# A change to a kernel

A Trainium2 kernel in raw Bass. Each change is traced through the code before it is run; then its result is given, and at the end why.

## The inputs

From the reference program:

~~~python
kernel_name = 'mk_gnn_resnorm_d4_gnn_r32_1eed57'
~~~

The reference program's inputs, by name, type and shape:

~~~text
x: float32 [50000, 128]
src: int32 [100000]
dst: int32 [100000]
L0_gnn_W1: float32 [128, 256]
L0_gnn_b1: float32 [256]
L0_gnn_W2: float32 [256, 128]
L0_gnn_b2: float32 [128]
L1_gnn_ws0: float32 [128, 256]
L1_gnn_wn0: float32 [128, 256]
L1_gnn_b0: float32 [256]
L1_gnn_ws1: float32 [256, 256]
L1_gnn_wn1: float32 [256, 256]
L1_gnn_b1: float32 [256]
L1_gnn_ws2: float32 [256, 128]
L1_gnn_wn2: float32 [256, 128]
L1_gnn_b2: float32 [128]
L2_gnn_W_msg: float32 [128, 128]
L2_gnn_b_msg: float32 [128]
L2_gnn_W_att: float32 [256, 1]
L2_gnn_b_att: float32 [1]
L2_gnn_W_ih: float32 [384, 128]
L2_gnn_b_ih: float32 [384]
L2_gnn_W_hh: float32 [384, 128]
L2_gnn_b_hh: float32 [384]
L2_gnn_gamma: float32 [128]
L2_gnn_beta: float32 [128]
L3_gnn_W_neigh: float32 [128, 128]
L3_gnn_b_neigh: float32 [128]
L3_gnn_W_self: float32 [128, 128]
L3_gnn_b_self: float32 [128]
~~~

## The kernel

This version passes the check below. Parts that the changes do not touch are left out, as marked.

~~~python
import math
from contextlib import ExitStack
import concourse.bass as bass
from concourse import mybir
F32 = mybir.dt.float32
F32R = mybir.dt.float32r
BF16 = mybir.dt.bfloat16
I32 = mybir.dt.int32
U32 = mybir.dt.uint32
ALU = mybir.AluOpType
ACT = mybir.ActivationFunctionType
AX_X = mybir.AxisListType.X
P = 128
# ... lines 14 to 16 left out
EDGES = 100000
BLK = 4
GRP = BLK * P
T = -(-NODES // GRP)
# ... lines 21 to 23 left out
SG = 4
SGN = SG * GRP
NSG = -(-T // SG)
KL = 5
K = 1 + SG * (KL - 1)
SLOTS = NSG * K
CELLS_ALL = NSG * SG * KL
BATCH = ((0, 5), (5, 9), (9, 13), (13, 17))
BATCHMAX = 5
SPARE = 80
EC = -(-EDGES // P)
TAIL = EDGES - (P - 1) * EC
FULL = EDGES // (P * P)
LEFT = EDGES - FULL * P * P
LEAD = 4
CW = 800
PER = GRP // P * 2
COLS = CW // PER
OFFS = 6
# ... lines 43 to 55 stand in the diff
PADV = 2000000
MW = D + 4
KEEP = 4
# ... lines 59 to 68 left out
LOW = [window(kl)[0] for kl in range(KL)]
WIDE = [window(kl)[1] - window(kl)[0] for kl in range(KL)]
WMAX = max(SG * SPARE, max(WIDE))
# ... lines 72 to 77 left out
def is_first(t, slots=2):
    return isinstance(t, int) and t < slots
# ... lines 80 to 83 left out
PASSED = []
def first_slot(c):
# ... lines 86 to 95 stand in the diff
        self.t = d if j is None else j * unroll + d
        self.u = d % 2
# ... lines 98 to 129 left out
def build_program(nc, x, src, dst, w1, b1, w2, b2, ws0, wn0, sb0, ws1, wn1, sb1, ws2, wn2, sb2,
# ... lines 131 to 133 left out
    def sb(name, shape, dt=F32):
        return top.enter_context(nc.sbuf_tensor(name, shape, dt))
# ... lines 136 to 154 left out
    deg_d = dram("deg_d", (T, GRP))
    dinv_d = dram("dinv_d", (T, GRP))
# ... lines 157 to 163 stand in the diff
    selfinv_n = sb("selfinv_n", [P, T * BLK])
    iota = sb("iota", [P, GRP])
    ident = sb("ident", [P, P])
    own = sb("own", [P, 1])
# ... lines 168 to 174 stand in the diff
    bn_a = sb("bn_a", [P, 1])
    bn_c = sb("bn_c", [P, 1])
# ... lines 177 to 201 left out
    bank = [top.enter_context(nc.psum_tensor(f"bank{i}", [P, 512], F32)) for i in range(8)]
    class Phase:
# ... lines 204 to 211 left out
        def pair(self, name, shape, dt=F32, n=2):
            return [self.tile(f"{name}{u}", shape, dt) for u in range(n)]
        def sem(self, name):
            self.own_sems.append(nc.alloc_semaphore(f"{self.name}_{name}"))
            return self.own_sems[-1]
        def sems(self, name, n=2):
            return [self.sem(f"{name}{u}") for u in range(n)]
# ... lines 219 to 243 left out
    def sort_and_scale():
        with ExitStack() as ctx:
            ph = Phase(ctx, "so")
            tmp, sem = ph.tile, ph.sem
            BL = FULL + 1
            si, di, ni = (tmp(n, [P, BL, P], I32) for n in ("src_i", "dst_i", "next_i"))
# ... lines 250 to 252 left out
            seen, total = tmp("seen", [P, 5]), tmp("total", [P, 5])
            ones, zeros = tmp("ones", [P, P]), tmp("zeros", [P, 512], BF16)
            below, corner = tmp("below", [P, P]), tmp("corner", [P, P])
            idxi = tmp("iota_i", [P, GRP], I32)
# ... lines 257 to 270 stand in the diff
            base = tmp("base", [P, COLS + 1])
# ... lines 272 to 278 stand in the diff
            parts = [tmp(f"parts{u}", [P, P, PACK], BF16) for u in range(PARTS)]
            filled, node, near = (tmp(n, [P, CELLS_ALL]) for n in ("filled", "node", "near"))
            spare = tmp("spare", [P, NSG])
            lows_i = node[:, :].bitcast(I32)
# ... lines 283 to 295 stand in the diff
            parted, started, ready = sem("parted"), sem("started"), sem("ready")
            picked, moved, judged, judgement = sem("picked"), sem("moved"), sem("judged"), sem("judgement")
# ... lines 298 to 300 left out
            loaded, scaled, stored = ph.sems("loaded", AHEAD), sem("scaled"), ph.sems("stored", AHEAD)
# ... lines 302 to 307 left out
            def spread(small):
                return small[:, 0:COLS].rearrange("p (j o) -> p j o", o=1).broadcast_to([P, COLS, PER])
            def by_group(tile):
                return tile[:, :].rearrange("p (t b) -> p t b", b=BLK)
# ... lines 312 to 344 stand in the diff
                    if t == T - 1:
                        sp.dma_start(xin[t % AHEAD][0:LASTP],
                                     x[(T - 1) * GRP:NODES, :].rearrange("(p b) f -> p (b f)", b=BLK))\
                          .then_inc(loaded[t % AHEAD], 16)
                    else:
                        sp.dma_start(xin[t % AHEAD], group_of(x[0:(T - 1) * GRP, :], t))\
                          .then_inc(loaded[t % AHEAD], 16)
                sp.wait_ge(padded, 2)
                many = FULL * P * P
                rest = LEFT // P
                for tile, e, off in ((si, src, 0), (di, dst, 0), (ni, dst, 1)):
# ... lines 356 to 360 left out
                    sp.dma_start(tile[rest:rest + 1, FULL, 0:LEFT - rest * P - off],
                                 e[off + many + rest * P:EDGES].rearrange("(o p) -> o p", o=1)).then_inc(got, 16)
                for t in range(FRESH):
                    load_rows(t)
                sp.wait_ge(padded, 4)
                for to, what in loads:
                    sp.dma_start(to, what, allow_slow_non_contiguous=True).then_inc(weighted, 16)
                sp.wait_ge(freed, 1)
                for t in range(FRESH, FRESH + SPENT):
                    load_rows(t)
                for t in range(T):
                    if t == JUDGED_AT:
                        sp.wait_ge(freed, 2)
# ... lines 374 to 376 left out
                    sp.dma_start(group_of(t_x0[0:NPAD, :], t), xin[t % AHEAD])\
                      .then_inc(stored[t % AHEAD], 16)
                    if 0 <= t - 2 < T - AHEAD:
                        sp.wait_ge(stored[(t - 2) % AHEAD], (t - 2) // AHEAD * 16 + 16)
                        load_rows(t - 2 + AHEAD)
                sp.wait_ge(copied, 2)
                sp.dma_start(dinv_d, rows[0]).then_inc(kept_d, 16)
                sp.dma_start(inv_d, rows[1]).then_inc(kept_d, 16)
                sp.wait_ge(kept_d, 32)
                sp.wait_ge(weighted, 16 * len(loads))
# ... lines 387 to 393 stand in the diff
                pe.wait_ge(marked, 1)
                for n in range(BL):
                    last = pe.transpose(bank[2 + n // 4][:, n % 4 * P:(n % 4 + 1) * P], coded[:, n, :], ident[:, :])
# ... lines 397 to 401 left out
                pe.wait_ge(kept, 4)
                for n in range(2):
                    pe.matmul(bank[2 + n][:, :], zeros[:, 0:P], zeros[:, :], start=True, stop=False,
                              skip_group_check=True)
                pe.wait_ge(parted, 1)
                pe.matmul(bank[0][:, 0:COLS], ones[:, :], part[:, :], start=True, stop=True).then_inc(started, 1)
                def shift_piece(i):
                    pe.wait_ge(cummed, i + 1)
                    a, b = PIECES[i]
                    pe.matmul(bank[1][:, a:b], below[:, :], cum[:, a + 1:b + 1, BLK - 1], start=True, stop=False,
                              skip_group_check=True)
                    pe.matmul(bank[1][:, a:b], corner[:, :], cum[:, a:b, BLK - 1], start=False, stop=True,
                              skip_group_check=True).then_inc(shifted, 1)
                for n in range(ROUNDS):
# ... lines 416 to 418 left out
                    for c0 in range(n * PACK, min(n * PACK + PACK, EC)):
                        to, off = max(first_slot(c0), 0), first_slot(c0)
                        while to < min(off + OFFS, CELLS_ALL):
# ... lines 422 to 428 left out
                            to = upto
                        to, off = max(first_cell(c0), 0), first_cell(c0)
                        while to < min(off + CELLS, T * BLK):
# ... lines 432 to 437 left out
                            to = upto
                    last.then_inc(moved, 1)
                    for i in range(len(PIECES)):
                        if n == LAST_ROUND[i]:
                            shift_piece(i)
# ... lines 443 to 448 stand in the diff
                last.then_inc(flipped, 1)
# ... lines 450 to 457 stand in the diff
                    act.activation(root[:, a:b, :], root[:, a:b, :], ACT.Sqrt).then_inc(rooted, 1)
                take_root(0)
                for t in range(T):
                    for i, (a, b) in enumerate(PIECES):
                        if t == a:
                            act.wait_ge(inverted, i + 1)
                    act.wait_ge(loaded[t % AHEAD], t // AHEAD * 16 + 16)
                    for b in range(BLK):
                        f = slice(b * D, (b + 1) * D)
                        last = act.activation(xin[t % AHEAD][:, f], xin[t % AHEAD][:, f], ACT.Copy,
                                              scale=col(dinv_n, t * BLK + b))
# ... lines 469 to 473 left out
            def _(dve):
                steps = [0]
                def then(ins):
                    steps[0] += 1
                    ins.then_inc(chain, 1)
                    dve.wait_ge(chain, steps[0])
# ... lines 480 to 488 stand in the diff
                dve.memset(s_t[:, 0:LEAD], 0.0)
                dve.memset(start[:, :], 0.0)
# ... lines 491 to 508 stand in the diff
                then(dve.tensor_tensor(ends_, df_, nf_, ALU.not_equal))
# ... lines 510 to 527 stand in the diff
                dve.tensor_tensor(above[:, :], d[:, :], bound[:, :], ALU.is_ge)
                then(dve.tensor_copy(i1[:, :], d_t[:, :]))
                dve.wait_ge(started, 1)
                then(dve.tensor_copy(start[:, 1:COLS + 1], bank[0][:, 0:COLS]))
# ... lines 532 to 546 left out
                dve.tensor_scalar(i2[:, :], i1[:, :], 2, None, ALU.logical_shift_right)
                then(dve.tensor_tensor(b[:, :], b[:, :], over[:, :], ALU.mult))
                dve.tensor_scalar(i3[:, :], i1[:, :], BLK - 1, None, ALU.bitwise_and)
                then(dve.tensor_tensor(c[:, :], c[:, :], b[:, :], ALU.add))
# ... lines 551 to 557 stand in the diff
                dve.tensor_copy(a[:, :], i2[:, :])
                then(dve.tensor_scalar(i3[:, :], i3[:, :], P - 1, None, ALU.bitwise_and))
                dve.scalar_tensor_tensor(out=by_block(b), in0=by_block(above), scalar=float(KL),
# ... lines 561 to 566 left out
                then(dve.scalar_tensor_tensor(out=cell[:, :], in0=loop[:, :], scalar=FAR, in1=cell[:, :],
                                              op0=ALU.mult, op1=ALU.add))
                dve.wait_ge(kept, 4)
                then(dve.tensor_copy(i3[:, :], s_t[:, :]))
# ... lines 571 to 582 stand in the diff
                        .broadcast_to([P, n, m])
                def upward(n, m):
                    return iota[:, 0:m].rearrange("p (o i) -> p o i", o=1).broadcast_to([P, n, m])
                def lay_values(j):
                    if j >= 2:
                        dve.wait_ge(moved, (j - 1) * PIECE // PACK)
# ... lines 589 to 619 left out
                def invert_roots(i):
                    dve.wait_ge(rooted, i + 1)
                    t0, t1 = PIECES[i]
                    dve.reciprocal(by_group(dinv_n)[:, t0:t1, :], root[:, t0:t1, :]).then_inc(inverted, 1)
# ... lines 624 to 627 left out
                def judge_order():
# ... lines 629 to 634 left out
                    dve.memset(filled[:, 0:1], 0.0).then_inc(freed, 1)
                for n in range(ROUNDS):
# ... lines 637 to 643 left out
                    dve.tensor_tensor(parts[n % PARTS][:, :, 0:m],
                                      spot[:, LEAD + n * PACK:LEAD + n * PACK + m].rearrange("p (o c) -> p o c", o=1)
                                      .broadcast_to([P, P, m]), ramp[:, :, 0:m], ALU.is_equal).then_inc(picked, 1)
                    for i in range(len(PIECES) - 1):
# ... lines 648 to 651 left out
                        if n == LAST_ROUND[i] + (3 if i < 3 else 4):
# ... lines 653 to 665 stand in the diff
                                             in1=v[:, :, 2], op0=ALU.mult, op1=ALU.add)
# ... lines 667 to 705 left out
                dve.tensor_copy(general[:, :], total[:, 0:1])
# ... lines 707 to 716 stand in the diff
                dve.tensor_tensor(brz_c[:, :], bih_c[:, 0:2], bhh_c[:, 0:2], ALU.add)
                dve.tensor_tensor(b3_r[:, :, :], b3_r[:, :, :], b3b_r[:, :, :], ALU.add)
                then(dve.scalar_tensor_tensor(out=wsx_s[:, :], in0=wn_s[:, :], scalar=own[:, 0:1],
# ... lines 720 to 722 left out
                for i in range(2):
                    dve.tensor_copy(rows[i], bank[2 + i][0:T, :]).then_inc(copied, 1)
    class EdgeRows:
        def __init__(self, ph, table, width, split=False):
            self.table, self.width = table, width
            self.rings = 1 if split else 2
            self.rows = ph.tile("rows", [P, K + 1 if split else 2 * K, width])
# ... lines 730 to 732 left out
            self.onehot = ph.tile("onehot", [P, K + 1, WMAX], F32R if split else F32)
            self.index = ph.pair("index", [P, BATCHMAX], U32, n=2 * SG)
            self.indexed = ph.sem("index_copied")
            self.gathered = ph.sems("rows_gathered", 2 * SG)
            self.split = ph.sem("rows_hi")
            self.ready = ph.sem("rows_ready")
            self.summed = ph.sem("rows_summed")
        def place(self, q, k):
            if k == 0:
                return 0 if q.e < SG else BATCH[0][1]
            return k if k < BATCH[0][1] else k + 1
# ... lines 744 to 748 left out
        def aim(self, dve, q):
            if not is_first(q.t, self.rings * SG):
                if self.halves:
                    dve.wait_ge(self.ready, q.t - 3)
                else:
                    dve.wait_ge(self.summed, q.t - (4 if q.r == 0 else 7))
# ... lines 755 to 769 left out
        def free(self, eng, q):
            if not is_first(q.t, SG):
                eng.wait_ge(self.summed, q.t - 3)
        def take_hi(self, act, q):
# ... lines 774 to 776 left out
            act.activation(self.hi[:, a:b, :], self.rows[:, a:b, :], ACT.Copy).then_inc(self.split, 1)
# ... lines 778 to 793 left out
        def on_vector(self, dve, stages, ahead=None):
            ahead = ahead or (3 if self.halves else 4)
            aim = [(0, lambda q: self.aim(dve, q))]
            rest = [(ahead + lag, stage) for lag, stage in stages]
            over_groups(dve, aim + rest if self.halves else rest + aim)
# ... lines 799 to 805 stand in the diff
                    sources = [(self.rows, self.row(q, k))]
                    if self.halves:
# ... lines 808 to 814 stand in the diff
    class LayerNorm:
# ... lines 816 to 851 left out
        def normalise(self, act, q, to, z):
            act.wait_ge(self.scaled, q.t + 1)
            for b in range(BLK):
                last = act.activation(to[:, b * D:(b + 1) * D], z[:, b * D:(b + 1) * D], ACT.Identity,
                                      bias=self.shift[q.u][:, b:b + 1], scale=self.rstd[q.u][:, b:b + 1])
            last.then_inc(self.applied, 1)
    class PairedLayerNorm:
# ... lines 859 to 889 left out
        def root(self, act, q):
            if q.u == 1:
                act.wait_ge(self.varied, q.n + 1)
                act.activation(self.std[q.r // 2][:, :], self.spread[q.r // 2][:, :], ACT.Sqrt,
                               bias=ln_eps[:, 0:1], scale=1.0 / D).then_inc(self.rooted, 1)
# ... lines 895 to 906 left out
        def normalise(self, act, q, to, z):
            act.wait_ge(self.scaled, q.n + 1)
            two = q.r // 2
            for b in range(BLK):
                i = q.u * BLK + b
                last = act.activation(to[:, b * D:(b + 1) * D], z[:, b * D:(b + 1) * D], ACT.Identity,
                                      bias=self.shift[two][:, i:i + 1], scale=self.rstd[two][:, i:i + 1])
            last.then_inc(self.applied, 1)
    def load(sp, q, to, what, loaded, free=None, slots=2):
        if free is not None and not (isinstance(q.t, int) and q.t < slots):
            wait_for(sp, free, q.t - (slots - 1))
        sp.dma_start(to, what).then_inc(loaded, 16)
    def store(sp, q, to, what, made, stored):
        wait_for(sp, made, q.t + 1)
        sp.dma_start(to, what).then_inc(stored[q.d % len(stored)], 16)
    def all_stored(sp, *stored):
        for sems in stored:
            for u, sem in enumerate(sems):
                sp.wait_ge(sem, 16 * ((T + len(sems) - 1 - u) // len(sems)))
    def own_group(table, t):
        return group_of(table, t + way["rows"])
    def kept_slab(kept, q):
        return kept[:, bass.ds(q.use(KEEP) * GRP, GRP)]
    def nodes(tile):
# ... lines 931 to 936 stand in the diff
        with ExitStack() as ctx:
            ph = Phase(ctx, "gs")
            row, spot = ph.tile("row", [P, SLOTS], I32), ph.tile("spot", [P, 1], I32)
            spot_f = ph.tile("spot_f", [P, 1])
            made, link = ph.sem("made"), ph.sem("link")
# ... lines 942 to 945 left out
            def _(pool):
                pool.iota(by_slot(row)[:, :, 0:1], pattern=[[0, NSG], [0, 1]], base=0, channel_multiplier=1)\
                    .then_inc(made, 1)
                pool.iota(by_slot(row)[:, :, 1:K], pattern=[[SGN, NSG], [P, K - 1]], base=0,
                          channel_multiplier=1).then_inc(made, 1)
                pool.iota(spot[:, :], pattern=[[0, 1]], base=0, channel_multiplier=1).then_inc(made, 1)
# ... lines 952 to 966 left out
    def general_sums(table, width, kind="rows"):
        JUNK = NPAD + P
        sums = sums_by_width[width]
        with ExitStack() as ctx:
            ph = Phase(ctx, f"sums{len(summed_for)}")
            summed_for.append(table)
            si, di = ph.tile("src", [P, EC], I32), ph.tile("dst", [P, EC], I32)
# ... lines 974 to 976 left out
            zero, ones = ph.tile("zero", [P, BLK * width]), ph.tile("ones", [P, P])
# ... lines 978 to 981 left out
            rows, theirs = ph.tile("rows", [P, width]), ph.tile("theirs", [P, width])
            att = ph.tile("att", [P, 1])
            part = ph.tile("part", [P, width])
            degs = ph.tile("degs", [P, T, BLK])
            made, filled, got, link = ph.sem("made"), ph.sem("filled"), ph.sem("got"), ph.sem("link")
            spread, matched, gathered = ph.sem("spread"), ph.sem("matched"), ph.sem("gathered")
            aimed, weighed, summed = ph.sem("aimed"), ph.sem("weighed"), ph.sem("summed")
# ... lines 989 to 993 left out
            def _(sp):
# ... lines 995 to 1004 left out
                sp.dma_start(sums[NPAD:NPAD + P, 0:width], zero[:, 0:width]).then_inc(copied, 16)
                sp.dma_start(sums[JUNK:JUNK + P, 0:width], zero[:, 0:width]).then_inc(copied, 16)
# ... lines 1007 to 1020 left out
                else:
                    sp.wait_ge(copied, 16 * moves)
                    sp.dma_start(table[0:NPAD, :], sums[0:NPAD, 0:width]).then_inc(copied, 16)
# ... lines 1024 to 1081 left out
                    def then(ins):
                        at[0] += 1
                        ins.then_inc(link, 1)
                        dve.wait_ge(link, c * links + (3 + at[0]))
# ... lines 1086 to 1143 left out
                def then(ins):
                    steps[0] += 1
                    ins.then_inc(link, 1)
                    dve.wait_ge(link, steps[0])
# ... lines 1148 to 1484 left out
            kept, added, rested = ph.sem("kept"), ph.sem("added"), ph.sem("rested")
# ... lines 1486 to 1597 left out
    def sage_third():
        with ExitStack() as ctx:
# ... lines 1600 to 1663 left out
            def _(act):
                def catch(q):
                    act.wait_ge(e.summed, q.t + 1)
                    if not is_first(q.t):
                        act.wait_ge(flipped, q.t - 1)
                    act.activation(planes(agg[q.u]), nodes(bank[q.u]), ACT.Copy).then_inc(caught, 1)
                def weight(q):
# ... lines 1671 to 1673 left out
                    for b in range(BLK):
                        last = act.activation(scaled[q.u][:, b * D:(b + 1) * D],
                                              bank[2 + q.u][:, b * D:(b + 1) * D], ACT.Copy,
                                              scale=col(inv_n, q.t * BLK + b))
# ... lines 1678 to 1682 left out
                def hold(q):
# ... lines 1684 to 1687 left out
                    act.activation(xt[q.u][:, :], bank[4][:, :], ACT.Copy).then_inc(held, 1)
                def note(q):
# ... lines 1690 to 1692 left out
                    act.activation(hx[q.u][:, :], bank[5][:, :], ACT.Copy).then_inc(noted, 1)
# ... lines 1694 to 1696 left out
            def _(dve):
# ... lines 1698 to 1706 left out
                def bias(q):
# ... lines 1708 to 1720 left out
    def attend(kept):
        XS = 8
        with ExitStack() as ctx:
# ... lines 1724 to 1726 left out
            own_rows = ph.pair("own", [P, BLK * MW])
            asks, loaded_a = ph.pair("asks", [P, SGN]), ph.sems("loaded_a")
            logit, att = ph.pair("logit", [P, BLK]), ph.pair("att", [P, BLK])
# ... lines 1730 to 1752 stand in the diff
            @block.sync
            def _(sp):
                def load_asks(q):
                    s = q.d % XS
                    if q.r == 0:
                        if not is_first(q.t, XS):
                            wait_for(sp, opens, q.t - SG)
                        whole = not (isinstance(q.t, int) and q.t >= T // SG * SG)
                        n = SGN if whole else SGN // 2
                        sp.dma_start(asks[s // SG][:, 0:n],
                                     asks_d.rearrange("t f -> (t f)")[bass.ds(q.t * GRP, n)]
                                     .rearrange("(o f) -> o f", o=1).broadcast_to([P, n]))\
                          .then_inc(loaded_a[s // SG], 16)
# ... lines 1766 to 1775 left out
            def _(pe):
                def sums(q):
                    e.fetched(pe, q)
# ... lines 1779 to 1790 stand in the diff
                    if not is_first(q.t):
                        pe.wait_ge(opened, q.t - 1)
                    xq = x2[q.d % XS]
                    for g in range(2):
                        f = slice(g * P, (g + 1) * P)
                        to = bank[GATES[q.u][g]]
# ... lines 1797 to 1805 left out
            def _(act):
                def open_(q):
                    e.arrived(act, q)
                    act.wait_ge(loaded_a[q.d % XS // SG], q.use(XS) * 16 + 16)
                    e.free(act, q)
                    for k in range(*BATCH[q.r]):
# ... lines 1812 to 1820 left out
                        last = act.activation(hot, ask, ACT.Sigmoid, bias=e.rows[:, e.row(q, k), D:D + 1])
                    last.then_inc(opens, 1)
                def weigh(q):
# ... lines 1824 to 1829 stand in the diff
                        last = act.activation(mine[q.u][:, b, :], own_rows[q.u][:, b * MW:b * MW + D],
                                              ACT.Copy, scale=att[q.u][:, b:b + 1])
                    last.then_inc(mailed, 1)
                def hold(q):
                    act.wait_ge(e.summed, q.t + 1)
                    if not is_first(q.t):
                        act.wait_ge(joined, q.t - 1)
                    act.activation(planes(agg[q.u]), nodes(bank[q.u]), ACT.Copy).then_inc(agged, 1)
# ... lines 1838 to 1851 left out
            def _(dve):
                def choose(q):
                    dve.wait_ge(opens, q.t + 1)
# ... lines 1855 to 1860 left out
                def look(q):
                    dve.wait_ge(loaded_m[q.u], q.n * 16 + 16)
                    if not is_first(q.t):
                        dve.wait_ge(weighed, q.t - 1)
# ... lines 1865 to 1875 left out
                       .then_inc(mixed, 1)
# ... lines 1877 to 1884 stand in the diff
                    dve.tensor_tensor(new, new, zg[q.u][:, :], ALU.mult)\
# ... lines 1886 to 1897 left out
    def batch_normed(kept):
        XS = 8
        with ExitStack() as ctx:
# ... lines 1901 to 1904 left out
            loaded_h, loaded_x = ph.sems("loaded_h", XS), ph.sems("loaded_x", XS)
            scaled, turned, stored = ph.sem("scaled"), ph.sem("turned"), ph.sems("stored", 4)
# ... lines 1907 to 1921 left out
            def _(act):
                def apply(q):
                    if not is_first(q.t, 4):
                        act.wait_ge(stored[q.r], q.m * 16)
# ... lines 1926 to 1930 left out
            def _(pe):
                def join(q):
# ... lines 1933 to 1937 left out
                    for b in range(BLK):
                        f = slice(b * P, (b + 1) * P)
                        pe.matmul(bank[s][:, f], y[q.r][:, f], ident[:, :], start=True, stop=False,
                                  skip_group_check=True)
# ... lines 1942 to 1982 left out
            stored = ph.sems("stored")
# ... lines 1984 to 2055 left out
    with top:
# ... lines 2057 to 2071 left out
        with nc.sbuf_tensor("kept", [P, -(-T // KEEP) * GRP], F32) as kept:
# ... lines 2073 to 2099 left out
~~~

## The check

Each version is built for the chip and then run in the instruction-level simulator with its race detector on. The run must end, and the outputs must be finite and agree with the reference within bounds. A version can fail by a data race, a semaphore race, a deadlock, NaN or inf, wrong values, a read of memory that it has not written, or a refusal by the build. The simulator fills memory that was never written with NaN and refuses most reads of bytes that still belong to an earlier tile.

## Change 1, to the kernel above

~~~diff
--- before.py
+++ after.py
@@ -43,13 +43,13 @@
 CELLS = 2 * BLK
 PACK = 16
 PIECE = 8 * PACK
-AHEAD = 29
-FRESH = 10
-SPENT = 12
+AHEAD = 30
+FRESH = 9
+SPENT = 14
 FAR = 1e6
 MID = 195
-JUDGE_ROUND = 2
-JUDGED_AT = 3
+JUDGE_ROUND = 7
+JUDGED_AT = 12
 PARTS = 3
 SELF = 1 << 22
 NOWHERE = 1 << 20
@@ -86,10 +86,10 @@
     return (KL * c >> 3) - 3
 def first_cell(c):
     return 4 * ((c + 20) >> 3) - 12
-PIECES = ((0, 6), (6, 14), (14, 24), (24, 36), (36, 50), (50, 64), (64, 82), (82, T))
+PIECES = ((0, 6), (6, 14), (14, 24), (24, 36), (36, 50), (50, 64), (64, 80), (80, 92), (92, T))
 LAST_ROUND = [next(n for n in range(EC) if all(first_cell(c) >= b * BLK for c in range((n + 1) * PACK, EC)))
               for _, b in PIECES]
-ROOT_AT = (None, 5, 13, 23, 34, 47, 61, 76)
+ROOT_AT = (None, 5, 13, 23, 34, 47, 61, 77, 90)
 class Turn:
     def __init__(self, j, unroll, d):
         self.j, self.unroll, self.d = j, unroll, d
@@ -157,7 +157,6 @@
     inv_d = dram("inv_d", (T, GRP))
     idx = sb("idx", [P, SLOTS], U32)
     dcol = sb("dcol", [P, SLOTS])
-    dsg = sb("dsg", [P, SLOTS])
     dinv_n = sb("dinv_n", [P, T * BLK])
     dinv2_n = sb("dinv2_n", [P, T * BLK])
     inv_n = sb("inv_n", [P, T * BLK])
@@ -168,7 +167,6 @@
     general = sb("general", [P, 1], I32)
     own1 = sb("own1", [P, 1])
     id_own1 = sb("id_own1", [P, P])
-    id_own = sb("id_own", [P, P])
     bn_acc = sb("bn_acc", [P, T + BLK - 1, 6])
     bn_mv = sb("bn_mv", [P, 2])
     ln_eps = sb("ln_eps", [P, 1])
@@ -257,14 +255,13 @@
             shift_i = tmp("shift_i", [P, PER], I32)
             e_f, bound, shift = tmp("edge_f", [P, CW]), tmp("bound", [P, CW]), tmp("shift", [P, PER])
             since = tmp("since", [P, CW])
-            far_iota = tmp("far_iota", [P, CELLS])
+            far_iota, plus = tmp("far_iota", [P, CELLS]), tmp("plus", [P, 1])
             low, width, apart = tmp("low", [P, KL]), tmp("width", [P, KL]), tmp("apart", [P, SG])
             s_t, d_t = tmp("src_t", [P, CW]), tmp("dst_t", [P, CW])
             loop, d, rank = tmp("loop", [P, CW]), tmp("d", [P, CW]), tmp("rank", [P, CW])
             i1, i2, i3 = (tmp(f"int{i}", [P, CW], I32) for i in range(3))
             e_i, bound_i, since_i = i1, i2, i3
             a, b, c = (tmp(f"a{i}", [P, CW]) for i in range(3))
-            high_i, rest_i = c[:, :].bitcast(I32), tmp("rest_i", [P, CW], I32)
             above, over = tmp("above", [P, CW]), tmp("over", [P, CW])
             part, start = tmp("part", [P, COLS]), tmp("start", [P, COLS + 2])
             here, more, step = (tmp(n, [P, COLS]) for n in ("here", "more", "step"))
@@ -272,7 +269,8 @@
             cell = tmp("cell", [P, CW])
             slot = e_f
             spot, ramp = tmp("spot", [P, CW], BF16), tmp("ramp", [P, P, PACK], BF16)
-            pack, pack_e = [s_t, tmp("pack", [P, CW])], rest_i[:, :].bitcast(F32)
+            pack, pack_e = [tmp(f"pack{n}", [P, CW]) for n in range(2)], tmp("pack_e", [P, CW])
+            high_i, rest_i = (t[:, :].bitcast(I32) for t in (c, pack[1]))
             hot, lit = tmp("hot", [P, PIECE, OFFS]), tmp("lit", [P, PIECE, CELLS])
             value = [tmp(f"value{u}", [P, PIECE, OFFS, 2]) for u in range(2)]
             count = [tmp(f"count{u}", [P, PIECE, CELLS]) for u in range(2)]
@@ -283,13 +281,13 @@
             cum = tmp("cum", [P, T + 1, BLK])
             deg, root = tmp("deg", [P, T, BLK]), tmp("root", [P, T, BLK])
             rows = [t[:, :, :, :].rearrange("p c o f -> p (c o f)")[0:T, 0:GRP] for t in value]
-            spent = [t[:, 0:GRP] for t in (d, rank, a, b, c, above, over, loop, bound, since)] +\
+            spent = [t[:, 0:GRP] for t in (d, rank, a, b, c, above, over, loop, bound, since, s_t, d_t)] +\
                     [t[:, 0:GRP].bitcast(F32) for t in (i1, i2)]
             told = [t[:, :, :].rearrange("p b i -> p (b i)")[:, 0:GRP] for t in (sf, df, nf, ends)] +\
                    [t[:, :, :].rearrange("p b i -> p (b i)")[:, 0:GRP].bitcast(F32) for t in (si, di, ni)]
             xin = [tmp(f"x{u}", [P, GRP])[:, :] for u in range(FRESH)] + spent + told
             assert len(spent) == SPENT and len(xin) == AHEAD
-            freed = sem("freed")
+            freed, drawn, averaged = sem("freed"), sem("drawn"), sem("averaged")
             made, padded, got, weighted = sem("made"), sem("padded"), sem("got"), sem("weights")
             chain, cast, marked = sem("chain"), sem("cast"), sem("marked")
             turned, kept, zeroed = sem("turned"), sem("kept"), sem("zeroed")
@@ -312,33 +310,33 @@
             @block.gpsimd
             def _(pool):
                 pool.iota(idxi[:, :], pattern=[[1, GRP]], base=0, channel_multiplier=0).then_inc(made, 1)
-                pool.iota(e_i[:, :], pattern=[[P, CW]], base=-LEAD * P, channel_multiplier=1).then_inc(made, 1)
-                pool.iota(bound_i[:, :].rearrange("p (j i) -> p j i", i=PER), pattern=[[GRP, COLS], [0, PER]],
-                          base=0, channel_multiplier=0).then_inc(made, 1)
                 pool.iota(shift_i[:, :], pattern=[[KL, PER]], base=24 - KL * LEAD, channel_multiplier=0)\
                     .then_inc(made, 1)
-                pool.iota(since_i[:, :].rearrange("p (j i) -> p j i", i=PER), pattern=[[GRP, COLS], [P, PER]],
-                          base=1 - GRP, channel_multiplier=1).then_inc(made, 1)
-                pool.iota(high_i.rearrange("p (k i) -> p k i", i=4), pattern=[[2, CW // 4], [0, 4]],
-                          base=-2 - MID, channel_multiplier=0).then_inc(made, 1)
-                pool.iota(rest_i[:, :].rearrange("p (k i) -> p k i", i=4), pattern=[[0, CW // 4], [P, 4]],
-                          base=-256, channel_multiplier=1).then_inc(made, 1)
-                pool.iota(lows_i.rearrange("p (g k) -> p g k", k=KL), pattern=[[GRP, CELLS_ALL // KL], [0, KL]],
-                          base=256, channel_multiplier=0).then_inc(made, 1)
                 pool.memset(zeros[:, :], 0.0).then_inc(made, 1)
                 pool.memset(ident[:, :], 0.0).then_inc(made, 1)
                 pool.memset(below[:, :], 0.0).then_inc(made, 1)
                 pool.memset(corner[:, :], 0.0).then_inc(made, 1)
-                for k in range(KL):
-                    pool.memset(low[:, k:k + 1], float(LOW[k])).then_inc(made, 1)
-                    pool.memset(width[:, k:k + 1], float(WIDE[k])).then_inc(made, 1)
-                for r in range(SG):
-                    pool.memset(apart[:, r:r + 1], float(SPARE * r + 1)).then_inc(made, 1)
-                pool.wait_ge(made, 12 + 2 * KL + SG)
+                pool.wait_ge(made, 6)
                 for tile, base in ((ident, 0), (below, 1), (corner, 1 - P)):
                     pool.affine_select(out=tile[:, :], in_=tile[:, :], compare_op=ALU.not_equal, fill=1.0,
                                        base=base, pattern=[[-1, P]], channel_multiplier=1).then_inc(made, 1)
-            MADE = 15 + 2 * KL + SG
+                pool.iota(bound_i[:, :].rearrange("p (j i) -> p j i", i=PER), pattern=[[GRP, COLS], [0, PER]],
+                          base=256, channel_multiplier=0).then_inc(made, 1)
+                pool.iota(since_i[:, :].rearrange("p (j i) -> p j i", i=PER), pattern=[[GRP, COLS], [P, PER]],
+                          base=1 - GRP, channel_multiplier=1).then_inc(made, 1)
+                pool.iota(e_i[:, :], pattern=[[P, CW]], base=256 - LEAD * P, channel_multiplier=1).then_inc(made, 1)
+                pool.iota(high_i.rearrange("p (k i) -> p k i", i=4), pattern=[[2, CW // 4], [0, 4]],
+                          base=-2 - MID, channel_multiplier=0).then_inc(drawn, 1)
+                pool.iota(rest_i.rearrange("p (k i) -> p k i", i=4), pattern=[[0, CW // 4], [P, 4]],
+                          base=-256, channel_multiplier=1).then_inc(drawn, 1)
+                for k in range(KL):
+                    pool.memset(low[:, k:k + 1], float(LOW[k])).then_inc(drawn, 1)
+                    pool.memset(width[:, k:k + 1], float(WIDE[k])).then_inc(drawn, 1)
+                for r in range(SG):
+                    pool.memset(apart[:, r:r + 1], float(SPARE * r + 1)).then_inc(drawn, 1)
+                pool.iota(lows_i.rearrange("p (g k) -> p g k", k=KL), pattern=[[GRP, CELLS_ALL // KL], [0, KL]],
+                          base=256, channel_multiplier=0).then_inc(drawn, 1)
+            MADE, DRAWN = 12, 3 + 2 * KL + SG
             @block.sync
             def _(sp):
                 def load_rows(t):
@@ -387,7 +385,7 @@
                 all_stored(sp, stored)
             @block.tensor
             def _(pe):
-                pe.wait_ge(made, MADE)
+                pe.wait_ge(made, 9)
                 for n in range(4):
                     pe.matmul(bank[4 + n][:, :], zeros[:, 0:P], zeros[:, :], start=True, stop=False,
                               skip_group_check=True)
@@ -443,6 +441,7 @@
                 pe.wait_ge(judged, 1)
                 pe.matmul(bank[0][:, 0:5], ones[:, :], seen[:, :], start=True, stop=True).then_inc(judgement, 1)
                 pe.wait_ge(inverted, len(PIECES))
+                pe.wait_ge(averaged, 1)
                 for i, tile in enumerate((dinv_n, inv_n)):
                     for k in range(BLK):
                         last = pe.transpose(bank[2 + i][0:T, k * P:(k + 1) * P], by_group(tile)[:, :, k], ident[:, :])
@@ -450,8 +449,10 @@
             @block.scalar
             def _(act):
                 act.wait_ge(turned, 2)
-                act.activation(s_t[:, LEAD:LEAD + 512], bank[0][:, :], ACT.Copy).then_inc(kept, 1)
-                act.activation(s_t[:, LEAD + 512:CW], bank[1][:, 0:CW - LEAD - 512], ACT.Copy).then_inc(kept, 1)
+                act.activation(s_t[:, LEAD:LEAD + 512], bank[0][:, :], ACT.Identity, bias=plus[:, 0:1],
+                               scale=ones[:, 0:1]).then_inc(kept, 1)
+                act.activation(s_t[:, LEAD + 512:CW], bank[1][:, 0:CW - LEAD - 512], ACT.Identity,
+                               bias=plus[:, 0:1], scale=ones[:, 0:1]).then_inc(kept, 1)
                 def take_root(i):
                     act.wait_ge(counted, i + 1)
                     a, b = PIECES[i]
@@ -480,9 +481,11 @@
                 flat = [t[:, :, :].rearrange("p b i -> p (b i)") for t in (si, di, ni, sf, df, nf, ends)]
                 si_, di_, ni_, sf_, df_, nf_, ends_ = flat
                 coded_, scrap_ = (t.rearrange("p b i -> p (b i)") for t in (coded, scrap))
-                dve.memset(si_, 0)
-                dve.memset(di_, PADV).then_inc(padded, 1)
-                dve.memset(ni_, PADV).then_inc(padded, 1)
+                def halves(tile):
+                    return tile[:, :].bitcast(BF16).rearrange("p (e h) -> p e h", h=2)
+                dve.memset(si[:, FULL, :], 0)
+                dve.memset(di[:, FULL, :], PADV).then_inc(padded, 1)
+                dve.memset(ni[:, FULL, :], PADV).then_inc(padded, 1)
                 dve.memset(wm_s[:, :], 0.0).then_inc(padded, 1)
                 dve.memset(bm_r[:, :, :], 0.0).then_inc(padded, 1)
                 dve.memset(d_t[:, 0:LEAD], float(PADV))
@@ -491,18 +494,16 @@
                 dve.memset(base[:, :], 0.0)
                 dve.memset(cum[:, 0:1, :], -257.0 - 256.0 * MID)
                 dve.memset(ln_eps[:, :], LN_EPS)
+                dve.memset(plus[:, :], 256.0)
                 then(dve.memset(ones[:, :], 1.0))
-                dve.wait_ge(made, MADE)
+                dve.wait_ge(made, 2)
                 dve.tensor_copy(iota[:, :], idxi[:, :])
-                dve.tensor_copy(e_f[:, :], e_i[:, :])
-                dve.tensor_copy(bound[:, :], bound_i[:, :])
                 then(dve.tensor_scalar(shift_i[:, :], shift_i[:, :], 3, None, ALU.logical_shift_right))
-                dve.tensor_copy(since[:, :], since_i[:, :])
+                dve.tensor_copy(ramp[:, :, :], iota[:, 0:P].rearrange("p (i o) -> p i o", o=1)
+                                .broadcast_to([P, P, PACK]))
                 then(dve.tensor_copy(shift[:, :], shift_i[:, :]))
                 dve.tensor_scalar(far_iota[:, :], iota[:, 0:CELLS], FAR, None, ALU.add)
                 then(dve.tensor_scalar(shift[:, :], shift[:, :], -1.0, 1.0, ALU.mult, ALU.add))
-                dve.tensor_copy(ramp[:, :, :], iota[:, 0:P].rearrange("p (i o) -> p i o", o=1)
-                                .broadcast_to([P, P, PACK]))
                 dve.wait_ge(got, 16 * 9)
                 dve.tensor_copy(df_, di_)
                 then(dve.tensor_copy(nf_, ni_))
@@ -510,18 +511,21 @@
                 dve.scalar_tensor_tensor(out=coded_, in0=ends_, scalar=float(SELF), in1=df_,
                                          op0=ALU.mult, op1=ALU.add).then_inc(marked, 1)
                 dve.tensor_copy(sf_, si_).then_inc(cast, 1)
-                dve.tensor_copy(a[:, :], high_i)
-                then(dve.tensor_copy(b[:, :], rest_i[:, :]))
-                then(dve.tensor_scalar(i2[:, :], b[:, :].bitcast(I32), 16, None, ALU.logical_shift_right))
-                then(dve.tensor_tensor(rest_i[:, :], i2[:, :], a[:, :].bitcast(I32), ALU.bitwise_or))
+                dve.wait_ge(made, MADE)
+                dve.tensor_copy(bound[:, :], bound_i[:, :])
+                dve.tensor_copy(since[:, :], since_i[:, :])
+                then(dve.tensor_copy(e_f[:, :], e_i[:, :]))
                 dve.wait_ge(turned, 1)
-                dve.tensor_copy(d_t[:, LEAD:LEAD + 512], bank[2][:, :]).then_inc(kept, 1)
-                then(dve.tensor_copy(d_t[:, LEAD + 512:CW], bank[3][:, 0:CW - LEAD - 512]))
+                dve.tensor_scalar(d_t[:, LEAD:LEAD + 512], bank[2][:, :], 256.0, None, ALU.add).then_inc(kept, 1)
+                then(dve.tensor_scalar(d_t[:, LEAD + 512:CW], bank[3][:, 0:CW - LEAD - 512], 256.0, None, ALU.add))
                 dve.tensor_scalar(loop[:, :], d_t[:, :], float(SELF), None, ALU.is_ge).then_inc(kept, 1)
                 then(dve.scalar_tensor_tensor(out=a[:, :], in0=d_t[:, :], scalar=float(1 - SELF), in1=bound[:, :],
                                               op0=ALU.add, op1=ALU.is_equal))
                 then(dve.tensor_tensor(a[:, :], a[:, :], since[:, :], ALU.mult))
                 dve.tensor_reduce(part[:, :], by_block(a), AX_X, ALU.add).then_inc(parted, 1)
+                dve.wait_ge(drawn, 2)
+                dve.tensor_copy(halves(pack_e)[:, :, 1], high_i)
+                dve.tensor_copy(halves(pack_e)[:, :, 0], rest_i)
                 dve.tensor_tensor(rank[:, :], e_f[:, :], d_t[:, :], ALU.subtract)
                 then(dve.scalar_tensor_tensor(out=d[:, :], in0=loop[:, :], scalar=-float(SELF), in1=d_t[:, :],
                                               op0=ALU.mult, op1=ALU.add))
@@ -551,7 +555,7 @@
                 dve.tensor_copy(a[:, :], i2[:, :])
                 then(dve.tensor_copy(d[:, :], i3[:, :]))
                 dve.tensor_copy(i2[:, :], c[:, :])
-                then(dve.scalar_tensor_tensor(out=b[:, :], in0=a[:, :], scalar=float(SELF // BLK), in1=c[:, :],
+                then(dve.scalar_tensor_tensor(out=b[:, :], in0=a[:, :], scalar=float((SELF + 256) // BLK), in1=c[:, :],
                                               op0=ALU.subtract, op1=ALU.max))
                 dve.tensor_scalar(i2[:, :], i2[:, :], 7, None, ALU.arith_shift_right)
                 then(dve.tensor_copy(i3[:, :], b[:, :]))
@@ -571,12 +575,8 @@
                 for n, numbers in enumerate((i3, i1)):
                     dve.tensor_scalar(i2[:, :], numbers[:, :], 8, None, ALU.logical_shift_right)
                     then(dve.tensor_scalar(numbers[:, :], numbers[:, :], 255, None, ALU.bitwise_and))
-                    dve.tensor_copy(a[:, :], i2[:, :])
-                    then(dve.tensor_copy(b[:, :], numbers[:, :]))
-                    dve.tensor_scalar(a[:, :], a[:, :], 1.0, None, ALU.add)
-                    then(dve.tensor_scalar(i2[:, :], b[:, :].bitcast(I32), 16, None, ALU.logical_shift_right))
-                    then(dve.tensor_tensor(pack[n][:, :].bitcast(I32), i2[:, :], a[:, :].bitcast(I32),
-                                           ALU.bitwise_or))
+                    dve.tensor_copy(halves(pack[n])[:, :, 1], i2[:, :])
+                    then(dve.tensor_copy(halves(pack[n])[:, :, 0], numbers[:, :]))
                 dve.memset(filled[:, 0:1], 0.0).then_inc(freed, 1)
                 def cols(tile, c0, n, m):
                     return tile[:, LEAD + c0:LEAD + c0 + n].rearrange("p (c o) -> p c o", o=1)\
@@ -653,13 +653,16 @@
                             invert_roots(i)
                 add_ranks(len(PIECES) - 1)
                 count_nodes(len(PIECES) - 1)
+                invert_roots(len(PIECES) - 2)
                 lows = lit[:, :, :].rearrange("p c o -> p (c o)")[:, 0:CELLS_ALL]
+                dve.wait_ge(drawn, DRAWN)
                 then(dve.tensor_copy(lows, lows_i))
                 then(dve.tensor_tensor(by_slot(lows), by_slot(lows), table(low), ALU.add))
                 sums = [t[:, :, :, :].rearrange("p c o f -> p (c o f)")[:, 0:3 * 4 * P] for t in value]
                 for n in range(4):
                     last = dve.tensor_copy(sums[n // 3][:, n % 3 * 4 * P:(n % 3 + 1) * 4 * P], bank[4 + n][:, :])
                 then(last)
+                invert_roots(len(PIECES) - 1)
                 for what, lo, hi in ((sums[0], 0, 3 * P), (sums[1], 3 * P, CELLS_ALL)):
                     v = what[:, 0:(hi - lo) * 4].rearrange("p (s f) -> p s f", f=4)
                     dve.scalar_tensor_tensor(out=near[:, lo:hi], in0=v[:, :, 3], scalar=256.0,
@@ -707,10 +710,8 @@
                 then(dve.tensor_scalar(own[:, :], total[:, 0:1], -1.0, 1.0, ALU.mult, ALU.add))
                 then(dve.tensor_scalar(own1[:, :], own[:, :], 1.0, None, ALU.add))
                 dve.tensor_scalar(id_own1[:, :], ident[:, :], own1[:, 0:1], None, ALU.mult)
-                dve.tensor_scalar(id_own[:, :], ident[:, :], own[:, 0:1], None, ALU.mult)
                 then(dve.reciprocal(by_group(inv_n), deg[:, :, :]))
-                dve.tensor_scalar(selfinv_n[:, :], inv_n[:, :], own[:, 0:1], None, ALU.mult)
-                invert_roots(len(PIECES) - 1)
+                dve.tensor_scalar(selfinv_n[:, :], inv_n[:, :], own[:, 0:1], None, ALU.mult).then_inc(averaged, 1)
                 dve.wait_ge(inverted, len(PIECES))
                 dve.tensor_scalar(dinv2_n[:, :], dinv_n[:, :], own1[:, 0:1], None, ALU.mult)
                 dve.wait_ge(weighted, 16 * len(loads))
@@ -799,7 +800,7 @@
         def fetched(self, pe, q):
             self.arrived(pe, q)
             pe.wait_ge(self.ready, q.t + 1)
-        def sum_by_feature(self, pe, q, banks, close=True):
+        def sum_by_feature(self, pe, q, banks, open_=True, close=True):
             todo = pieces(q.r)
             for h, to in enumerate(banks):
                 for i, (k, a, b, off) in enumerate(todo):
@@ -808,7 +809,8 @@
                         sources = [(self.hi, self.row(q, k)), (self.lo, self.row(q, k))]
                     for s, (part, at) in enumerate(sources):
                         last = pe.matmul(to[:, a:b], part[:, at, h * P:(h + 1) * P],
-                                         self.onehot[:, self.place(q, k), off:off + b - a], start=(i + s == 0),
+                                         self.onehot[:, self.place(q, k), off:off + b - a],
+                                         start=(open_ and i + s == 0),
                                          stop=(close and i + 1 == len(todo) and s + 1 == len(sources)),
                                          skip_group_check=True)
             return last
@@ -931,6 +933,10 @@
         return tile[:, :].rearrange("f (p b) -> f b p", b=BLK)
     def planes(tile):
         return tile[:, :].rearrange("f (b p) -> f b p", b=BLK)
+    def turn_into(pe, to, rows):
+        for b in range(BLK):
+            pe.matmul(nodes(to)[:, b, :], rows(b), ident[:, :], start=(b == 0), stop=False, is_transpose=True,
+                      skip_group_check=True)
     def row_of(a, t):
         return a[bass.ds(t, 1), :].broadcast_to([P, GRP])
     def general_slots():
@@ -1730,23 +1736,23 @@
             mine = ph.pair("mine", [P, BLK, D])
             agg = ph.pair("agg", [P, GRP])
             r, zg, mix, ng = (ph.pair(n, [P, GRP]) for n in ("r", "z", "mix", "n"))
-            hn = ph.pair("hn", [P, GRP])
+            hn = ph.pair("hn", [P, GRP], n=KEEP - 1)
             loaded_x, loaded_m = ph.sems("loaded_x", XS), ph.sems("loaded_m")
-            opens, weighed = ph.sem("opens"), ph.sem("weighed")
+            opens, weighed, kept_own = ph.sem("opens"), ph.sem("weighed"), ph.sem("kept_own")
             gated, mailed, agged = ph.sem("gated"), ph.sem("mailed"), ph.sem("agged")
             crossed, opened, mixed, tanhed = ph.sem("crossed"), ph.sem("opened"), ph.sem("mixed"), ph.sem("tanhed")
             hx, loaded_h = ph.pair("hx", [P, GRP], n=4), ph.sems("loaded_h", 4)
             joined = ph.sem("joined")
             GATES = ((3, 4), (2, 7))
             link, link3, moved = ph.sem("link"), ph.sem("link3"), ph.sem("moved")
-            stored = ph.sems("stored")
+            stored = ph.sems("stored", KEEP)
             block = ctx.enter_context(nc.Block())
             def width_of(q, k):
                 if k == 0 and isinstance(q.t, int) and q.t >= T // SG * SG:
                     return SPARE * (T % SG)
                 return wide(k)
             def new_h(q):
-                return kept_slab(kept, q) if q.d % KEEP == 0 else hn[q.u][:, :]
+                return kept_slab(kept, q) if q.r == 0 else hn[q.r - 1][:, :]
             @block.gpsimd
             def _(pool):
                 e.fetch(pool)
@@ -1779,12 +1785,8 @@
                     pe.wait_ge(mailed, q.t + 1)
                     if not is_first(q.t):
                         pe.wait_ge(agged, q.t - 1)
-                    e.sum_by_feature(pe, q, [bank[q.u]], close=False)
-                    for b in range(BLK):
-                        last = pe.matmul(nodes(bank[q.u])[:, b, :], mine[q.u][:, b, :],
-                                         id_own[:, :], start=False, stop=(b == BLK - 1),
-                                         skip_group_check=True)
-                    last.then_inc(e.summed, 1)
+                    turn_into(pe, bank[q.u], lambda b: mine[q.u][:, b, :])
+                    e.sum_by_feature(pe, q, [bank[q.u]], open_=False).then_inc(e.summed, 1)
                 def gates(q):
                     pe.wait_ge(agged, q.t + 1)
                     pe.wait_ge(loaded_x[q.d % XS], q.use(XS) * 16 + 16)
@@ -1824,6 +1826,8 @@
                     act.wait_ge(gated, q.t + 1)
                     act.activation(att[q.u][:, :], logit[q.u][:, :], ACT.Sigmoid).then_inc(weighed, 1)
                     act.wait_ge(weighed, q.t + 1)
+                    act.activation(att[q.u][:, :], att[q.u][:, :], ACT.Copy, scale=own[:, 0:1]).then_inc(kept_own, 1)
+                    act.wait_ge(kept_own, q.t + 1)
                     if not is_first(q.t):
                         act.wait_ge(e.summed, q.t - 1)
                     for b in range(BLK):
@@ -1877,8 +1881,8 @@
                 def move(q):
                     new = new_h(q)
                     dve.wait_ge(tanhed, q.t + 1)
-                    if not is_first(q.t):
-                        dve.wait_ge(stored[q.u], q.n * 16)
+                    if q.r != 0 and not is_first(q.t, KEEP):
+                        dve.wait_ge(stored[q.r], q.m * 16)
                     dve.tensor_tensor(new, x2[q.d % XS][:, :], ng[q.u][:, :], ALU.subtract)\
                        .then_inc(link3, 1)
                     dve.wait_ge(link3, q.t * 2 + 1)
~~~

### Trace

1. Hunks in order:
 - Constants: AHEAD 30, FRESH 9, SPENT 14, JUDGE_ROUND 7, JUDGED_AT 12; nine PIECES, nine ROOT_AT.
 - `dsg` and `id_own` dropped.
 - Tiles: `plus` added; `pack`, `pack_e` separate; `rest_i` aliases `pack[1]`; `s_t`, `d_t` join `spent`; semaphores `drawn`, `averaged`.
 - Pool: iotas reordered, `made` and `drawn` split, bases +256.
 - PE: waits `made` 9, later `averaged` 1.
 - ACT: `s_t` through Identity with bias 256.
 - DVE: tail memsets, `halves` packing, +256 on `d_t`, `(SELF + 256) // BLK`.
 - DVE end: `invert_roots` placement, `drawn`/`averaged`.
 - `sum_by_feature` gains `open_`; `turn_into` added.
 - `attend`: `hn` of 3, `stored` of 4, `kept_own`, transposes for `mine`.

2. Ring counts. `spent` has 12+2=14, `told` 4+3=7, and 9+14+7=30, so the assert holds. Each `spent` view takes 512 of 800 columns. With `s_t`, `d_t` reloaded after `freed` 1, does anything still read them? `tensor_copy(i3, s_t)` is waited by `then`, and `pack[0]` is no longer `s_t`. `freed` rides on the later memset of `filled`. Printed `d_t` reads all precede it; the body of `judge_order` is left out.

3. SP at JUDGED_AT. Rows 0..22 load before the loop. For t=2..11 the loop loads t+28=30..39 into slots 0..9. At t=12 it waits `freed` 2, raised in DVE round 7. DVE meanwhile needs `rooted` 1 at round 6, from `take_root(0)` before any x row. ACT can run to t=22 on loads already issued. No cycle.

4. PIECES by hand. `first_cell(c) >= 4b` means c >= 8b+4. LAST_ROUND is 3, 7, 12, 18, 25, 32, 40, 46, 48 (ROUNDS=49, the last by the empty test). Inverts fall at 6, 10, 15, 22, 29, 36, 44. Piece 7 would be at 50, past round 48. Is it lost? The added `invert_roots(len(PIECES) - 2)` after the loop performs it, and piece 8 follows later. The placement of its ranks and counts is left out; rounds 47 and 48 exist for a lag of one or two.

5. Root deadlock. ACT takes root 7 at t=77, needing `inverted` 7 (DVE round 44, from root 6 at t=61). ACT at t=80 waits `inverted` 8, which DVE gives after rounds. DVE's last invert waits `rooted` 9, ACT's t=90; ACT gets there on `inverted` 8 and SP's loads, which by then wait on no further DVE step. ACT at t=92 waits `inverted` 9. Closed by that order.

6. `made`: idxi 1, shift 2, zeros 3, ident 4, below 5, corner 6, three selects 7 to 9, bound 10, since 11, e_i 12. DVE's wait 2 covers `idxi`, `shift_i`; PE's 9 covers all its Pool-written operands; MADE=12 covers `i1..i3`, which DVE writes only later. Pool's own wait of 6 stays before the selects. All increments ride on compute instructions of one engine, so each threshold has one set.

7. `drawn`: high 1, rest 2, ten `low`/`width`, four `apart`, lows: 17 = 3+10+4. DVE's wait 2 precedes reading `c` and `pack[1]`; printed DVE writes of both come later. `lows_i` (`node`) is read after DRAWN. Printed uses of `low` sit after DRAWN; left-out lines hold the rest.

8. The 256 offset. `d_t - SELF + 1 == bound` becomes node+257 == 512j+256, the same test. `rank = e_f - d_t` cancels. `above` compares node+256 with 512j+256. `a` is 64 larger for a marked edge, and `(SELF + 256) // BLK` removes 64 more. `i1 & 3` is unchanged. `loop` holds, as PADV+256 is below SELF. Values are below 2^23, exact in fp32. Some of the lines forming `c` are left out.

9. Packing. Formerly `a + 1` went high, with a=number>>8; now (number+256)>>8 is the same. Low is number & 255. `halves` index 1 is the upper half-word. In `pack_e` both ints are at most 256 in size, exact in bf16: high_i runs -197..201, rest_i -256..255. Its result bits are the same, in SBUF, where narrow writes carry no PSUM rule. Result bits are the same, in SBUF, where narrow writes carry no PSUM rule. The first four columns of `s_t` stay 0, but `cols` starts at LEAD. `i2` is rewritten only after the previous `then`.

10. ACT's Identity reads `plus` and `ones`. DVE memsets both before `then(ones)`, then raises `marked`; PE waits it and raises `turned`. Ordered. Operands are [P,1] fp32, legal; x·1+256 is exact.

11. Tail memsets write row FULL=6 of [P,7,P]. Rows 0..5 are the FULL*P*P=98304 loaded edges; that DMA line is left out, but `many` is that count. `padded` 2 still follows all three.

12. `averaged` rides on `selfinv_n`, after the waited reciprocal of `inv_n`. PE waits it and `inverted` 9, so both transposed tiles are ready, and banks 2 and 3 are free as DVE is past its reads.

13. `turn_into`. `start=(b == 0)` clears the bank's bits; b=1..3 write disjoint strided columns with bits clear, hence overwrite. Would the following `open_=False` matmuls overwrite `mine`? The Trainium skill's PSUM page says an fp32 transpose sets the bits; only 2- and 1-byte ones do not. `mine` and `ident` are F32, so the sums add. No later `start` hits that bank. `agged` q.t-1 guards reuse; PE finishes matmuls in order, so `summed` on the last covers the transposes.

14. `att` rescale. The wait `weighed` q.t+1 precedes the in-place Copy, and `kept_own` q.t+1 precedes the reads. Multiplying by `own` per source partition equals `id_own`'s diagonal. `own` comes from an earlier phase.

15. `hn`. r=0 uses `kept`, r=1..3 use hn[0..2]. `stored[q.d % 4]` matches `stored[q.r]`; at t=5, r=1, m=1, the wait 16 is t=1's store. The r=0 slab is not reused, so needs none. The final wait counts by len(sems).

16. Space. In sorting: +3200 packs, -2048 x tile, -1700 `dsg`, -512 `id_own`, plus a few bytes: a net fall. `attend` adds 2048 against 2212 freed.

17. Forecast: a pass. The riskiest new access is accumulation onto transposed data in `bank[q.u]`, closed by the fp32 bits of step 13. Remaining doubt is in left-out lines using `c` and the lagged counts.

Verdict before the run: it passes the check (chance of passing: 80 in 100).

### Result

The version passed the check. It also gave the right result on a Trainium2 chip.

## Why change 1 passed

A near version failed with a data race:

~~~text
RaceCondition: Single-core race (core 0)
WRITE(inv_n) without proper synchronization with prior op READ(inv_n) which is PE instruction #1641, but this WRITE is only synchronized with PE instructions through #1636.
Prior Instruction I-2298 :  PE Matmult out=[dt.float32@bank3_set:[[512, 98], [1, 128]]] in=[dt.float32@ident_set:[[128, 128], [1, 128]], dt.float32@inv_n_set:[[392, 128], [4, 98]]] start_tensor_calc=True stop_tensor_calc=True is_transpose=True tile_size=(128, 128) tile_position=(0, 0) 
Current Instruction I-3306 : DVE Reciprocal out=[dt.float32@inv_n_set:[[392, 128], [1, 392]]] in=[dt.float32@so_deg_set:[[392, 128], [1, 392]]]  update:S[so_chain]++1
~~~

From that version to this one:

~~~diff
--- before.py
+++ after.py
@@ -288,5 +288,5 @@
             xin = [tmp(f"x{u}", [P, GRP])[:, :] for u in range(FRESH)] + spent + told
             assert len(spent) == SPENT and len(xin) == AHEAD
-            freed, drawn, sourced = sem("freed"), sem("drawn"), sem("sourced")
+            freed, drawn, averaged = sem("freed"), sem("drawn"), sem("averaged")
             made, padded, got, weighted = sem("made"), sem("padded"), sem("got"), sem("weights")
             chain, cast, marked = sem("chain"), sem("cast"), sem("marked")
@@ -442,4 +442,5 @@
                 pe.matmul(bank[0][:, 0:5], ones[:, :], seen[:, :], start=True, stop=True).then_inc(judgement, 1)
                 pe.wait_ge(inverted, len(PIECES))
+                pe.wait_ge(averaged, 1)
                 for i, tile in enumerate((dinv_n, inv_n)):
                     for k in range(BLK):
@@ -711,5 +712,5 @@
                 dve.tensor_scalar(id_own1[:, :], ident[:, :], own1[:, 0:1], None, ALU.mult)
                 then(dve.reciprocal(by_group(inv_n), deg[:, :, :]))
-                dve.tensor_scalar(selfinv_n[:, :], inv_n[:, :], own[:, 0:1], None, ALU.mult)
+                dve.tensor_scalar(selfinv_n[:, :], inv_n[:, :], own[:, 0:1], None, ALU.mult).then_inc(averaged, 1)
                 dve.wait_ge(inverted, len(PIECES))
                 dve.tensor_scalar(dinv2_n[:, :], dinv_n[:, :], own1[:, 0:1], None, ALU.mult)
~~~

The change moves `invert_roots(len(PIECES) - 1)` from after `selfinv_n` to just after the copies of banks 4 to 7 into `sums`. DVE therefore raises the last `inverted` before it runs `then(dve.reciprocal(by_group(inv_n), deg[:, :, :]))`. PE's `pe.wait_ge(inverted, len(PIECES))` formerly came late enough to cover `inv_n` too; after the move it covers only `dinv_n`, while the loop over `(dinv_n, inv_n)` transposes both.

The line that keeps this right is `pe.wait_ge(averaged, 1)`, with `.then_inc(averaged, 1)` on the `selfinv_n` instruction. That instruction follows the reciprocal, whose completion `then` has awaited through `chain`.

The near version has neither line. Its message shows the result: DVE `Reciprocal` I-3306 writes `inv_n` unordered with PE's transpose I-2298, which reads `inv_n` into `bank3`. PE could transpose `inv_n` before DVE had filled it. The message reports the pair as a write after a read, but the program needs the opposite order.

The deciding rule comes from the code and the message: of DVE's own work, a wait on `inverted` orders only what DVE finished before that increment.

The trace in hindsight. The forecast was right. Step 12 decided it: `averaged` follows the awaited reciprocal. It never said that moving the last invert made `averaged` necessary, and the closing step ranked the transposed accumulation as riskiest instead.

Step 4: "Inverts fall at 6, 10, 15, 22, 29, 36, 44." Pieces 3 to 6 use a lag of 4 on rounds 18, 25, 32, 40, so this is right: 22, 29, 36, 44.

Step 16: 3200-2048-1700-512 is -1060 bytes per partition, and the one new small tile, `plus`, adds 4, so "a net fall" stands.

Steps 2, 4, 7, 8 and 11 rested partly on left-out lines; the pass settles those doubts in the simulator, and the reported chip run gave the right result.

To carry over. When the increment that a consumer waits on is moved earlier on the producing engine, list every buffer the consumer reads or writes after that wait and check that the producer's use of each still comes before the increment or is ordered another way, as by `averaged` here.
